# A change to a kernel

A Trainium2 kernel in raw Bass. Each change is traced through the code before it is run; then its result is given, and at the end why.

## The inputs

From the reference program:

~~~python
kernel_name = 'mk_hybrid_d2_jaxref_r8_174a96'
~~~

The reference program's inputs, by name, type and shape:

~~~text
L0_attn_a_x: float32 [2, 1024, 128]
L0_attn_a_Wq: float32 [1024, 128]
L0_attn_a_Wk: float32 [256, 128]
L0_attn_a_Wv: float32 [256, 128]
L0_attn_a_Wo: float32 [128, 1024]
L0_attn_a_qA: float32 [8, 128]
L0_attn_a_qB: float32 [1024, 8]
L0_attn_a_kA: float32 [8, 128]
L0_attn_a_kB: float32 [256, 8]
L0_attn_a_vA: float32 [8, 128]
L0_attn_a_vB: float32 [256, 8]
L0_attn_a_oA: float32 [8, 1024]
L0_attn_a_oB: float32 [128, 8]
L0_attn_b_Wq: float32 [128, 128]
L0_attn_b_bq: float32 [128]
L0_attn_b_Wk: float32 [128, 128]
L0_attn_b_bk: float32 [128]
L0_attn_b_Wv: float32 [128, 128]
L0_attn_b_bv: float32 [128]
L0_attn_b_Wo: float32 [128, 128]
L0_attn_b_bo: float32 [128]
L0_ffn_gate_query: float32 [16, 128]
L0_ffn_log_temp: float32 []
L0_ffn_w1: float32 [16, 128, 512]
L0_ffn_b1: float32 [16, 512]
L0_ffn_w2: float32 [16, 512, 128]
L0_ffn_b2: float32 [16, 128]
L1_attn_a_Wq: float32 [128, 128]
L1_attn_a_Wk: float32 [128, 128]
L1_attn_a_Wv: float32 [128, 128]
L1_attn_a_Wo: float32 [128, 128]
L1_attn_b_time_decay: float32 [128]
L1_attn_b_time_first: float32 [128]
L1_attn_b_time_mix_k: float32 [1, 1, 128]
L1_attn_b_time_mix_v: float32 [1, 1, 128]
L1_attn_b_time_mix_r: float32 [1, 1, 128]
L1_attn_b_W_key: float32 [128, 128]
L1_attn_b_W_value: float32 [128, 128]
L1_attn_b_W_receptance: float32 [128, 128]
L1_attn_b_W_output: float32 [128, 128]
L1_ffn_ln1_w: float32 [128]
L1_ffn_c_attn_w: float32 [128, 384]
L1_ffn_c_proj_w: float32 [128, 128]
L1_ffn_ln2_w: float32 [128]
L1_ffn_router_w: float32 [128, 8]
L1_ffn_w1: float32 [128, 2048]
L1_ffn_w2: float32 [2048, 128]
~~~

## The kernel

This version passes the check below. Parts that the changes do not touch are left out, as marked.

~~~python
from contextlib import ExitStack, contextmanager
import concourse.bass as bass
from concourse import mybir
import numpy as np
F32 = mybir.dt.float32
U32 = mybir.dt.uint32
BF16 = mybir.dt.bfloat16
F32R = mybir.dt.float32r
ALU = mybir.AluOpType
ACT = mybir.ActivationFunctionType
AX = mybir.AxisListType.X
P = 128
B, T = 2, 1024
NT = T // P
TT = B * NT
N = B * T
HALF = 512
MASKED = -1.0e30
NQ, NKV, HD, RANK = 16, 4, 64, 8
REP = NQ // NKV
LORA_SCALE = 16 / RANK
NH, HD8 = 16, 8
L0B_SCALE = 1.0 / np.sqrt(HD8 * 2.0) / 1.5
E0, DFF0, CAP, SINK = 16, 512, 32, 6
POOL_SLOTS = 3
LN_SERIES = 0.01
E1, F1, TOPK = 8, 256, 2
# ... lines 28 to 32 left out
    def sb(self, name, shape, dt=F32):
        self.names[name] = self.names.get(name, 0) + 1
        if self.names[name] > 1:
            name = f"{name}_{self.names[name]}"
        return self.ctx.enter_context(self.nc.sbuf_tensor(name, shape, dt))
# ... lines 38 to 43 left out
    S.nc.multi_engine_barrier(list(S.nc.engines), sems_to_clear=range(min(nums), max(nums) + 1))
# ... lines 45 to 56 left out
def layer_norm(S, src, loads=(), casts=()):
    with phase(S, 10) as (block, (dve_done, var_ready, std_ready, xn_ready, tp_ready, tp_read, src_landed, constants_landed, landed,
                                  cast)):
        if loads:
            @block.sync
            def _(sp):
                for n, (to, at) in enumerate(loads):
                    sp.dma_start(to, at).then_inc((src_landed, constants_landed, landed)[min(n, 2)], 16)
# ... lines 65 to 68 left out
        def _(dve):
# ... lines 70 to 86 left out
            for to, at in casts:
                dve.tensor_copy(to, at).then_inc(cast, 1)
# ... lines 89 to 109 left out
        self.chains, self.dst, self.bias, self.add_scale, self.rows = chains, dst, bias, add_scale, rows
        self.func, self.scale, self.row_bias = func, scale, row_bias
def products(S, units):
    on_dve = [u.add_scale is not None or u.row_bias is not None or (n % 2 == 0 and u.func is None) for n, u in enumerate(units)]
    before = [sum(on_dve[:n + 1]) for n in range(len(units))]
    def used(u):
        return max(sl.stop for sl, _ in u.chains)
    with phase(S, 3) as (block, (bank_ready, dve_read, act_read)):
        @block.tensor
        def _(pe):
            for n, u in enumerate(units):
                if n >= 4:
                    if on_dve[n - 4]:
                        pe.wait_ge(dve_read, before[n - 4])
                    else:
                        pe.wait_ge(act_read, n - 3 - before[n - 4])
# ... lines 126 to 130 left out
        def _(dve):
            for n, u in enumerate(units):
# ... lines 133 to 138 left out
                elif u.row_bias is not None:
                    dve.tensor_tensor(u.dst.rearrange("p (t c) -> p t c", c=P), bank.rearrange("p (t c) -> p t c", c=P),
                                      u.row_bias.unsqueeze(1).to_broadcast([P, HALF // P, P]), ALU.add).then_inc(dve_read, 1)
# ... lines 142 to 157 left out
def channel_units(S, w, dst, src=None, bias=None, func=None, scale=None):
# ... lines 159 to 161 left out
def token_units(S, w, dst, src=None, add_scale=None, bias=None):
    src = S.XTf if src is None else src
    units = []
# ... lines 165 to 169 left out
def passage(S, src, turn=None, pre=(), add=None, post=None, wcol=None, Y=None, to=None, loads=(), split=None):
    G, PS, eps = TT // 4, S.PS, 1e-5
    units = [u for g in range(G) for u in post[g]] if post else []
    per = len(units) // G
    widths = {}
    if split:
        parts, keys = split
        widths = {(g, n): min(HALF, w - g * HALF) for g in range(2) for n, w in enumerate((T, keys)) if w > g * HALF}
    on_dve = [u.row_bias is not None or n % per == per - 1 or divmod(n, per) in widths for n, u in enumerate(units)]
    before = [sum(on_dve[:n + 1]) for n in range(len(units))]
# ... lines 180 to 183 left out
    to = to or (lambda g: S.XTf[:, g * HALF:(g + 1) * HALF])
# ... lines 185 to 190 left out
    with phase(S, 19) as (block, (in_turned, in_copied, pre_ready, pre_read, stats_done, var_ready, std_ready, rstd_ready, y_done,
                                  xn_ready, tp_ready, tp_read, post_ready, dve_read, act_read, landed, part_done, rest_done,
                                  stored)):
        if loads or split:
            @block.sync
            def _(sp):
                for dst, at in loads:
                    sp.dma_start(dst, at).then_inc(landed, 16)
                for i in range(3 if split else 0):
                    for n, w in enumerate((T, keys)):
                        sp.wait_ge(part_done, max(part_no[g, n, i] for g in range(2) if (g, n) in widths))
                        for home in homes(S, 0, n, i, keys, True):
                            sp.dma_start(home.rearrange("d h t -> h d t"), parts[:, n, i, 0:w]).then_inc(stored, 16)
# ... lines 204 to 210 stand in the diff
                if g >= 2:
                    pe.wait_ge(in_copied, g - 1)
                for k in range(4):
                    m = pe.transpose(PS[:, g % 2, k * P:(k + 1) * P], turn[0][:, 4 * g + k, :], S.ident[:])
                m.then_inc(in_turned, 1)
            def first(g):
# ... lines 217 to 233 left out
            def last(g):
                pe.wait_ge(tp_read, g + 1)
                for n in range(per * g, per * (g + 1)):
                    if n >= 4:
                        if on_dve[n - 4]:
                            pe.wait_ge(dve_read, before[n - 4])
                        else:
                            pe.wait_ge(act_read, n - 3 - before[n - 4])
# ... lines 242 to 258 left out
        def _(act):
# ... lines 260 to 265 left out
            for g in range(G + 3):
# ... lines 267 to 272 left out
                if 0 <= g - 2 < G:
                    act.wait_ge(tp_ready, g - 1)
                    act.activation(to(g - 2), PS[:, g % 2, :], ACT.Copy, scale=1.0 if wcol is None else wcol).then_inc(tp_read, 1)
                if units and 0 <= g - 3 < G:
# ... lines 277 to 282 left out
                    for k, n, i in part_order if split else ():
                        if (k, i) in (((0, 0),), ((1, 0), (0, 1)), ((0, 2), (1, 1)), ((1, 2),))[g - 3]:
# ... lines 285 to 289 left out
                            else:
                                if i == 1:
                                    act.wait_ge(dve_read, before[per * k + n])
# ... lines 293 to 296 left out
        def _(dve):
# ... lines 298 to 327 left out
            for n, u in enumerate(units):
# ... lines 329 to 332 left out
                if on_dve[n]:
# ... lines 334 to 340 left out
                    elif u.row_bias is not None:
                        dve.tensor_tensor(u.dst.rearrange("p (t c) -> p t c", c=P), bank.rearrange("p (t c) -> p t c", c=P),
                                          u.row_bias.unsqueeze(1).to_broadcast([P, HALF // P, P]), ALU.add).then_inc(dve_read, 1)
                    else:
                        dve.tensor_copy(u.dst, bank).then_inc(dve_read, 1)
        @block.gpsimd
        def _(pool):
            for g in range(G if Y is not None else 0):
                pool.wait_ge(rstd_ready, g + 1)
# ... lines 350 to 363 stand in the diff
    out = []
    for side in range(2):
        js = range(4 * side, 4 * side + 4)
        for kt in range(nk(js[-1])):
            out.append((side, kt, P * next(n for n, j in enumerate(js) if nk(j) > kt)))
    return out
PBUFS, LAG = 4, 2
# ... lines 371 to 377 stand in the diff
    steps = [[] for _ in range(ng * nu + LAG + 5)]
    def spread(events, s0, n):
        for k, e in enumerate(events):
            steps[s0 + k * n // len(events)].append(e)
    if use_max:
        first, second = row_jobs(nk)
# ... lines 384 to 390 stand in the diff
                spread(jobs, s0, nu)
                steps[s0 + nu].append(whole)
            elif g >= lead:
                late = 2 if g == lead else -3
                spread(jobs, s0 + late, nu - 3 - late)
                steps[s0 + nu - 3].append(whole)
            elif second:
                rest = jobs[len(first):]
# ... lines 399 to 406 left out
    units = units_of(nk)
    for g in range(ng):
        for side in range(2):
# ... lines 410 to 413 left out
def four_heads(S, Q, K, V, AO, nk, tri, use_max, SLOTS):
    units, PS, nu, ng = units_of(nk), S.PS, len(units_of(nk)), B * NH // 4
    lead = 0 if not use_max else 2 if nu < 4 else 1
    steps = side_jobs(ng, nu, nk, use_max, lead)
    order = [e for events in steps for e in events]
    number = {e: n for n, e in enumerate(order)}
    turns = [e for e in order if e[0] == "turn"]
    turn_at = {e: k for k, e in enumerate(turns)}
# ... lines 422 to 440 stand in the diff
        return HALF - units[U % nu][2] <= HALF // 2
    visits = [0]
    for U in range(total):
        visits.append(visits[-1] + (1 if narrow(U) else 2))
    with phase(S, 26) as (block, sems):
        (cols_ready, exp_done, masked, pv_done, evicted, job_ready, job_read, split_done, c_split, c_copied,
         summed, part_done, rest_done, zeroed, v_ready, ones_set, stored) = sems[:17]
        loaded, c_loaded, half_landed = sems[17:21], sems[21:25], sems[25]
        def spare(e, w):
            return PS[:, ring[number[e] % len(ring)], 0:w]
# ... lines 451 to 459 stand in the diff
                b, h0 = divmod(4 * g, NH)
                if g >= SLOTS:
# ... lines 462 to 491 stand in the diff
                        sp.wait_ge(part_done, 2 * i + n + 1)
                        for to in homes(S, 1, n, i, keys, use_max):
# ... lines 494 to 501 stand in the diff
                if e[1] < lead:
                    load_c(e)
                    if e[2] == (0,):
                        load_group(lead)
            for g in range(SLOTS if lead == 2 else 1 + sum(e[2] == (0,) for e in turns), SLOTS):
                load_group(g)
            store_batch()
            for g in range(ng):
# ... lines 510 to 514 left out
                if lead < 2 and g + SLOTS < ng:
                    load_group(g + SLOTS)
        @block.tensor
        def _(pe):
            def cols(U, h):
                (g, u), n = divmod(U, nu), visits[U] + h
                side, kt, c0 = units[u]
                if h == 0 and u == 0:
                    pe.wait_ge(loaded[g % SLOTS], per_group * (g // SLOTS + 1))
# ... lines 524 to 543 stand in the diff
                side, kt, c0 = units[u]
                b, h0 = divmod(4 * g, NH)
# ... lines 546 to 552 stand in the diff
                for i in range(4):
                    m = pe.matmul(PS[32 * i:32 * (i + 1), 7, c0:HALF], S.Vx[:, NT * b + kt, h0 + i, :],
                                  S.Pt[:, U % PBUFS, i, c0:HALF], start=kt == 0, stop=u == last_unit(units, side),
                                  skip_group_check=True)
                m.then_inc(pv_done, 1)
            def scores(e):
# ... lines 559 to 573 stand in the diff
                    if j == 3:
                        m = hide(bank[:, 3 * P:].unsqueeze(1))
                elif kind == "tail":
                    piece(i, j, 0, HALF, T, True)
                    m = hide(bank[:, 3 * P:].unsqueeze(1))
                elif kind == "three":
                    k0 = (j - 2) * P
                    piece(i, j, 0, k0, k0 + 3 * P, True)
# ... lines 582 to 611 left out
            for s, events in enumerate(steps):
                U = s - 1
# ... lines 614 to 625 left out
        def evict(eng, V):
            (g, u), side = divmod(V, nu), units[V % nu][0]
            if u == last_unit(units, side):
                out = 2 * g + side
                eng.wait_ge(pv_done, V + 1)
                if out >= 2:
                    eng.wait_ge(job_read, number["divide", (out - 2) // 2, out % 2] + 1)
# ... lines 633 to 637 left out
        def _(act):
            def parts(i):
                for n in range(2):
                    if i:
                        act.wait_ge(rest_done, 2 * (i - 1) + n + 1)
                    act.activation(S.parts[:, n, i, 0:part_width[n]], chunks[n], ACT.Copy).then_inc(part_done, 1)
            for s in range(1, total + LAG + 2):
                U = s - 1
                if use_max and U in second_batch:
                    parts(second_batch[U])
                for half in range(1 if U < total and narrow(U) else 2):
                    if U < total:
                        side, kt, c0 = units[U % nu]
                        if U >= PBUFS and half == 0:
                            act.wait_ge(pv_done, U - PBUFS + 1)
# ... lines 653 to 660 left out
                        act.activation(S.Pt[:, U % PBUFS, 2 * half:2 * half + 2, c0:HALF], PS[:, bank:bank + 2, c0:HALF], ACT.Exp).then_inc(exp_done, 1)
# ... lines 662 to 664 left out
        def _(pool):
# ... lines 666 to 668 left out
            for b in range(B):
                pool.tensor_copy(S.Vx[:, NT * b:NT * (b + 1), :, 0:HD8], V[:, b].rearrange("p t (h e) -> p t h e", e=HD8)).then_inc(v_ready, 1)
            for U in range(total):
                if use_max and U in second_batch:
                    i = second_batch[U]
                    for n in range(2 if i < 2 else 0):
                        pool.wait_ge(part_done, 2 * i + n + 1)
# ... lines 676 to 682 stand in the diff
                                       channel_multiplier=-1).then_inc(masked, 1)
        @block.vector
        def _(dve):
            own = Chain(dve, split_done)
            def split_shift(e):
                k, g, sides = turn_at[e], e[1], e[2]
                dve.wait_ge(job_read, last_rows[e] + 1)
                if 1 in sides and nk(NT - 1) > 1:
# ... lines 691 to 699 stand in the diff
                dve.tensor_copy(out[:, 2], x).then_inc(c_split, 1)
            for s, events in enumerate(steps):
                V = s - 1 - LAG
                if not use_max and 0 <= V < total:
                    evict(dve, V)
                if not use_max and s - 1 in second_batch:
# ... lines 706 to 714 left out
                for e in events:
                    n, (what, g, job) = number[e], e
                    if what == "rows":
                        kind, heads, j = job
                        i = heads[0]
                        dve.wait_ge(job_ready, n + 1)
                        best = S.nmax[:, g % 2]
                        if kind == "full":
                            scores, out = spare(e, HALF), best[:, i, j:j + 1]
                        elif kind == "tail":
                            scores, out = spare(e, HALF), best[:, i, 11:12]
                        elif kind == "three":
                            at = j if j < 4 else j + 4
                            scores, out = spare(e, 3 * P), best[:, i, at:at + 1]
# ... lines 729 to 735 stand in the diff
                        for t in turns:
                            if last_rows[t] == n:
                                split_shift(t)
                    elif what == "turn":
                        k = turn_at[e]
                        dve.wait_ge(job_ready, n + 1)
                        if k >= 2:
                            dve.wait_ge(c_loaded[turns[k - 2][1] % SLOTS], c_landed(turns[k - 2]))
                        dve.tensor_copy(S.ct[0:48 * len(job), k % 2, :], c_psum(e)).then_inc(c_copied, 1)
                        dve.wait_ge(c_copied, k + 1)
                        dve.sem_inc(job_read, 1)
                    else:
# ... lines 748 to 752 left out
                        dve.reciprocal(inv, bank[:, :, :, HD8]).then_inc(summed, 1)
                        dve.wait_ge(summed, out + 1)
                        t0 = NT * b + 4 * side
                        dve.tensor_tensor(AO[:, t0:t0 + 4, HD8 * h0:HD8 * (h0 + 4)].rearrange("p t (i d) -> p t i d", d=HD8),
                                          bank[:, :, :, 0:HD8], inv.unsqueeze(3).to_broadcast([P, 4, 4, HD8]),
                                          ALU.mult).then_inc(job_read, 1)
def narrow_attention(S, Q, K, V, nk, tri, use_max):
# ... lines 760 to 766 stand in the diff
        AO = K.rearrange("p (t c) -> p t c", c=P)
        four_heads(S, Q, K, V.rearrange("p (b t c) -> p b t c", b=B, c=P), AO, nk, tri, use_max, SLOTS)
        S.ctx = outer
    return AO, Q
# ... lines 771 to 775 left out
def wide_jobs():
    rope = [[("rope", w, u) for u in range(6)] for w in range(WINDOWS)] + [[None] * 6]
    total, at = WINDOWS * STEPS, {-1: [("lora", 0, 0)] + rope[0][:3]}
    for w in range(WINDOWS):
        (u3, u4, u5), (n0, n1, n2, n3) = rope[w][3:], rope[w + 1][:4]
        value, out = ("value", w + 1) if w + 1 < WINDOWS else None, [("out", w - 1, i) for i in range(2)]
        if w == 0:
            jobs = {1: u3, 5: ("value", 0), 6: value, 7: u4, 11: u5, 15: n0, 19: n1, 23: n2, 27: n3, 31: ("lora", 0, 1)}
        elif w % 2:
            jobs = {1: u4, 5: u5, 9: ("lora", w // B + 1, 0) if value else None, 11: n0, 15: value, 16: out[0], 17: out[1],
                    19: n1, 23: n2, 27: n3}
        else:
            jobs = {1: u4, 5: u5, 9: n0, 13: value, 15: out[0], 17: out[1], 19: n1, 23: n2, 27: n3, 31: ("lora", w // B, 1)}
# ... lines 789 to 793 left out
def wide_heads(S, D, R):
    PS, total, x = S.PS, WINDOWS * STEPS, split_b(S.XTf)
    at = wide_jobs()
    order = [job for s in sorted(at) for job in at[s]]
    number, step_of = {job: n for n, job in enumerate(order)}, {job: s for s in at for job in at[s]}
    lead = len(at[-1])
    units = [job[1:3] for job in order if job[0] == "rope"]
# ... lines 801 to 818 left out
    def targets(u):
# ... lines 820 to 823 left out
        halves, h0 = (slice(0, HD), slice(HD, P)), REP * b + k // 2 * 2 - 2
        return [(halves[i], R.Qw[halves[i], h0 + i, n], R.Qw[halves[1 - i], h0 + i, n]) for i in range(2)]
    def low_parts(u):
        return sum(len(targets(n)) for n in range(u + 1))
# ... lines 828 to 832 left out
    with phase(S, 18) as (block, (rows_ready, max_done, exp_done, inv_done, pool_normed, act_normed, turned, act_copied,
                                  dve_copied, pv_done, o_read, job_ready, job_read, summed, hi_done, lo_done,
                                  w_loaded, o_loaded)):
        def scores(s):
            return PS[:, 2 * (s % 2):2 * (s % 2) + 2, :].rearrange("p a c -> p (a c)")
        @block.sync
        def _(sp):
            for g in range(1, NKV):
# ... lines 841 to 844 left out
                sp.wait_ge(job_ready, number["out", 2 * g - 1, 1] + 1)
# ... lines 846 to 848 left out
        def _(pe):
            def spare(job):
                n, bank = number[job], bank_of(job)
                before = [m for m in range(n) if bank_of(order[m]) == bank]
                if before:
                    pe.wait_ge(job_read, before[-1] + 1)
                if job[0] == "lora":
                    _, g, part = job
                    if g:
                        pe.wait_ge(*((o_loaded, 32 * g) if part else (w_loaded, 32 * g)))
                    if part == 0:
                        for i, (c0, c1) in enumerate(((0, 256), (256, 384), (384, 448))):
                            m = pe.matmul(PS[:, bank, c0:c1], R.la[:, i, :], R.lb[:, c0:c1], start=True, stop=True)
                    else:
                        for i in range(2):
                            m = pe.matmul(PS[:, bank, i * P:(i + 1) * P], R.oa[:, i * P:(i + 1) * P], R.ob[:], start=True, stop=True)
                elif job[0] == "rope":
                    pe.wait_ge(job_read, number["lora", job[1] // B, 0] + 1)
                    m = pe.matmul(PS[:, bank, :], columns(job), x[:, job[1] % B, job[2] % 2 * HALF:(job[2] % 2 + 1) * HALF],
                                  start=True, stop=True)
                elif job[0] == "value":
                    for k in range(NT):
                        m = pe.matmul(PS[:, bank, k * HD:(k + 1) * HD], x[:, job[1] % B, k * P:(k + 1) * P], R.W[:, 384:448],
                                      start=True, stop=True)
                else:
                    _, w, part = job
                    pe.wait_ge(job_read, number["lora", w // B, 1] + 1)
                    pe.wait_ge(o_read, 4 * (w + 1))
                    for k in range(4):
                        for i in range(2):
                            m = pe.matmul(PS[:, bank, k * P:(k + 1) * P], R.OT[:, i, (4 * part + k) * P:(4 * part + k + 1) * P],
                                          R.wo[:, i, :], start=i == 0, stop=i == 1)
                m.then_inc(job_ready, 1)
            for s in range(-1, total + NT + LATE + 3):
# ... lines 883 to 910 left out
                for v in (t - 2, t - 1) if 0 < t <= total and t % 2 == 0 else ():
# ... lines 912 to 914 left out
                    if v % STEPS == 0:
                        pe.wait_ge(job_read, number["value", v // STEPS] + 1)
# ... lines 917 to 926 left out
        def _(act):
            def high(u):
                act.wait_ge(summed, u + 1)
                for rows, hi, lo in targets(u):
                    ins = act.activation(hi, R.t_cos[rows, u % 3, :], ACT.Copy)
# ... lines 932 to 957 left out
        def _(dve):
            def turn_part(job, blocks):
                u = unit_no[job[1:]]
                for i in blocks:
                    src, to = slice(32 * i, 32 * i + 32), slice(32 * (i ^ 1), 32 * (i ^ 1) + 32)
                    ins = dve.scalar_tensor_tensor(R.t_sin[to, u % 3, :], PS[src, bank_of(job), :], scale_of(job),
                                                   R.sinT[src, job[2] % 2 * HALF:(job[2] % 2 + 1) * HALF], ALU.mult, ALU.mult)
                return ins
            def read(job):
                bank = bank_of(job)
                dve.wait_ge(job_ready, number[job] + 1)
                if job[0] == "lora":
# ... lines 970 to 973 left out
                    ins = dve.scalar_tensor_tensor(dst, PS[:, bank, 0:(448, 256)[part]], LORA_SCALE, dst, ALU.mult, ALU.add)
# ... lines 975 to 982 left out
                elif job[0] == "value":
                    ins = dve.tensor_copy(R.V[:, job[1] % B, :, :].rearrange("p t c -> p (t c)"), PS[:, bank, :])
                else:
# ... lines 986 to 988 left out
                    ins = dve.scalar_tensor_tensor(dst, PS[:, bank, :], 1.0, dst, ALU.mult, ALU.add)
# ... lines 990 to 1042 left out
        self.V = S.sb("l0a_v", [P, B, NT, HD])
# ... lines 1044 to 1054 left out
def attention_l0a(S, D, loads, casts):
    with ExitStack() as ctx:
        outer, S.ctx = S.ctx, ctx
        R = Wide(S)
        layer_norm(S, S.X, casts=casts, loads=loads[:2] + [
            (R.W[:], D["l0a_w"][0]), (R.lb[:], D["l0a_lb"][0]), (R.la[:], D["l0a_la"]), (R.cosT[:], D["rope_cos"]),
            (R.sinT[:], D["rope_sin"]), (R.wo[:], D["l0a_wo"][0]), (R.oa[:], D["l0a_oa"][0]), (R.ob[:], D["l0a_ob"])] + loads[2:])
        wide_heads(S, D, R)
        S.ctx = outer
def moe_l0(S, D, post, keys=None):
    with ExitStack() as ctx:
        outer, S.ctx = S.ctx, ctx
        tA, dA = S.sb("snk_t", [P, NT, B * E0]), S.sb("snk_d", [P, NT, B * E0])
        R = B * E0
# ... lines 1069 to 1073 left out
        IB = S.sb("idx_b", [P, R * CAP])
        diag = S.sb("diag_tmp", [P, 2, P])
# ... lines 1076 to 1089 left out
        PS = S.PS
# ... lines 1091 to 1258 left out
        with phase(S, 6) as (block, (up_ready, up_read, turned, gelu_done, eo_ready, eo_read)):
            @block.tensor
            def _(pe):
# ... lines 1262 to 1278 left out
                def down(q):
# ... lines 1280 to 1282 left out
                    for b in range(B):
                        for f in range(4):
                            for i in range(4):
                                c0 = B * CAP * (i % 2) + CAP * b
                                m = pe.matmul(PS[CAP * i:CAP * (i + 1), 4 + q % 2, b * P:(b + 1) * P],
                                              H[:, (2 * q + i // 2) % 4, f, c0:c0 + CAP], W2[:, 4 * q + i, f, :], start=f == 0, stop=f == 3,
                                              skip_group_check=True)
# ... lines 1290 to 1330 left out
        units = []
# ... lines 1332 to 1338 left out
        parts = W2.rearrange("p e f c -> p (e f c)").bitcast(BF16)[:, 0:2 * 3 * T].rearrange("p (n i t) -> p n i t", n=2, i=3)
        passage(S, S.X, pre=units, post=post, split=keys and (parts, keys))
        S.ctx = outer
def attention_l0b(S, D):
    with ExitStack() as ctx:
        outer, S.ctx = S.ctx, ctx
        Q, K, V = S.qkv
# ... lines 1346 to 1349 left out
        with ExitStack() as S.ctx:
            sq = S.sb("l0b_sq", [P, 4, NT, P])
            norm, half_bo = S.sb("l0b_norm", [P, 4, NT, NH]), S.sb("l0b_half_bo", [P, P])
            parts = S.sb("l0b_parts", [P, 2, 3, T], BF16)
# ... lines 1354 to 1356 left out
            with phase(S, 13) as (block, (squared, summed, rooted, inverse, done, divided, turned, copied, halved, part_done,
# ... lines 1358 to 1383 left out
                def _(dve):
# ... lines 1385 to 1390 left out
                    for c, (x, out) in enumerate(chunks):
# ... lines 1392 to 1396 left out
                        heads = x.rearrange("p t (h e) -> p t h e", e=HD8)
# ... lines 1398 to 1400 left out
                    for i in range(2):
                        dve.wait_ge(part_done, part_no[1, i])
                        keys = chunks[1][1]
# ... lines 1404 to 1422 left out
        S.ctx = ctx
        turn = narrow_attention(S, Q, K, V, lambda j: j + 1, "diag", False)
        passage(S, S.X, turn=turn, pre=token_units(S, w["o"], S.X, src=turn[1], add_scale=0.5))
        S.ctx = outer
def channel_qkv(S, q, k, v):
    Q, K, V = S.qkv
    return by_group(channel_units(S, q, Q, scale=HD8 ** -0.5), channel_units(S, k, K),
                    token_units(S, v, V.rearrange("p (t c) -> p t c", c=P)))
# ... lines 1431 to 1435 left out
def enter_l1(S, turn, pre):
    w = S.w["c_attn"]
    with ExitStack() as ctx:
        outer, S.ctx = S.ctx, ctx
        parts = S.sb("first_parts", [P, 2, 3, T], BF16)
        passage(S, S.X, turn=turn, pre=pre, Y=S.Y, wcol=S.ln1[:], post=channel_qkv(S, *(w[:, i * P:(i + 1) * P] for i in range(3))),
                split=(parts, T))
        S.ctx = outer
def block_l1(S, D):
    with ExitStack() as ctx:
        outer, S.ctx = S.ctx, ctx
        turn = narrow_attention(S, *S.qkv, lambda j: j + 1, "diag", True)
        pairs = E1 // 2
# ... lines 1449 to 1451 left out
        passage(S, S.Y, turn=turn, pre=token_units(S, S.w["c_proj"], S.Y, src=turn[1], add_scale=1.0), wcol=S.ln2[:], loads=loads)
        moe_l1(S, W1, W2, S.Y)
        S.ctx = outer
def moe_l1(S, W1, W2, Y):
# ... lines 1456 to 1460 left out
    PS = S.PS
    psr = PS[:, 7, 0:TT * E1].rearrange("p (t e) -> p t e", e=E1)
    with phase(S, 8) as (block, (routed, shifted, exped, done, h_ready, gelu_done, y_ready, y_read)):
# ... lines 1464 to 1507 left out
        def _(dve):
# ... lines 1509 to 1513 left out
            dve.tensor_tensor(lo[:], psr, wide(mx[:].unsqueeze(2)), ALU.subtract).then_inc(shifted, 1)
# ... lines 1515 to 1542 left out
def rwkv(S, D):
    with ExitStack() as ctx:
        outer, S.ctx = S.ctx, ctx
# ... lines 1546 to 1553 left out
        passage(S, S.X, add=S.Y, to=lambda g: Xs[:, g // 2, 1 + g % 2 * HALF:1 + (g % 2 + 1) * HALF])
# ... lines 1555 to 1639 left out
                        for c in range(B):
                            act.wait_ge(r_ready, c + 1)
                            act.activation(gate[:, c], banks(0, c), ACT.Sigmoid).then_inc(gated, 1)
        enter_l1(S, None, token_units(S, S.w["rwkv"]["o"], S.X, src=out.rearrange("p b t -> p (b t)"), add_scale=1.0))
# ... lines 1644 to 1651 stand in the diff
        S = Stage(nc, ctx)
        S.X, S.XN = S.sb("x_res", [P, TT, P]), S.sb("x_norm", [P, TT, P])
        S.XTf = S.sb("x_norm_t", [P, N])
        S.stats, S.mv, S.rstd = S.sb("ln_stats", [P, TT, 6]), S.sb("ln_mv", [P, TT, 2]), S.sb("ln_rstd", [P, 2, TT])
        S.PS = ctx.enter_context(nc.psum_tensor("psum_banks", [P, 8, HALF], F32))
        packed, c0, at = S.sb("packed", [P, sum(w for _, w in PACKED)]), 0, {}
        for name, w in PACKED:
            at[name], c0 = packed[:, c0:c0 + w], c0 + w
# ... lines 1660 to 1680 stand in the diff
        attention_l0b(S, D)
        enter_l1(S, *attention_l1a(S, D))
        block_l1(S, D)
        rwkv(S, D)
        block_l1(S, D)
        with phase(S, 2) as (block, (added, stored)):
# ... lines 1687 to 1692 left out
            def _(sp):
                for g in range(4):
                    four = slice(4 * g, 4 * g + 4)
                    sp.wait_ge(added, g + 1)
                    sp.dma_start(out.rearrange(by_token, p=P)[:, four, :], S.X[:, four, :]).then_inc(stored, 16)
                sp.wait_ge(stored, 16 * 4)
def layouts(i):
    f = np.float32
    D = {"x": i["L0_attn_a_x"].reshape(N, P)}
    tr = np.transpose
# ... lines 1703 to 1707 left out
    def per_group(q, k, v):
        return np.stack([np.concatenate([tr(q[c[0]]), tr(k[c[1]]), tr(v[c[2]])], axis=1) for c in cols])
# ... lines 1710 to 1718 left out
        D[n] = tr(i[src]) if src else i["L1_ffn_c_proj_w"]
# ... lines 1720 to 1722 left out
    D["ln1"], D["ln2"] = i["L1_ffn_ln1_w"].reshape(P, 1), i["L1_ffn_ln2_w"].reshape(P, 1)
    D["tmix"] = np.stack([i[f"L1_attn_b_time_mix_{x}"].reshape(P) for x in "kvr"], axis=1)
    D["tdecay"], D["tfirst"] = i["L1_attn_b_time_decay"].reshape(P, 1), i["L1_attn_b_time_first"].reshape(P, 1)
    D["l0f_w1"] = i["L0_ffn_w1"].reshape(4, 4, P, DFF0)
    D["l0f_w2"] = i["L0_ffn_w2"].reshape(4, 4, DFF0, P)
    D["l0f_b1"] = i["L0_ffn_b1"]
    D["l0f_b2"] = i["L0_ffn_b2"].reshape(4, 4, P)
# ... lines 1730 to 1737 stand in the diff
    inv = (f(1) / np.power(f(10000.0), np.arange(0, HD, 2, dtype=f) / f(HD))).astype(f)
    ang = np.arange(T, dtype=f)[:, None] * inv[None, :]
    c, s = tr(np.cos(ang)), tr(np.sin(ang))
    D["rope_cos"], D["rope_sin"] = np.concatenate([c] * 4), np.concatenate([s, -s] * 2)
    D["packed"] = np.concatenate([D.pop(n) for n, w in PACKED], axis=1)
    return {n: np.ascontiguousarray(a) for n, a in D.items()}
# ... lines 1744 to 1748 left out
    D = {n: nc.dram_tensor(f"in_{n}", a.shape, mybir.dt.from_np(a.dtype), kind="ExternalInput").ap()
         for n, a in arrays.items()}
# ... lines 1751 to 1754 left out
~~~

## The check

Each version is built for the chip and then run in the instruction-level simulator with its race detector on. The run must end, and the outputs must be finite and agree with the reference within bounds. A version can fail by a data race, a semaphore race, a deadlock, NaN or inf, wrong values, a read of memory that it has not written, or a refusal by the build. The simulator fills memory that was never written with NaN and refuses most reads of bytes that still belong to an earlier tile.

## Change 1, to the kernel above

~~~diff
--- before.py
+++ after.py
@@ -204,7 +204,7 @@
                 if loads:
                     sp.wait_ge(landed, 16 * len(loads))
                 if split:
-                    sp.wait_ge(stored, 16 * 6)
+                    sp.wait_ge(stored, 16 * 9)
         @block.tensor
         def _(pe):
             def turn_in(g):
@@ -350,14 +350,11 @@
                 for t in range(4 * g, 4 * g + 4):
                     pool.tensor_scalar(Y[:, t, :], src[:, t, :], S.mv[:, t, 0:1], S.rstd[:, 0, t:t + 1],
                                        ALU.subtract, ALU.mult).then_inc(y_done, 1)
-def short_keys(S, b, keys):
-    return S.k_parts[b, :, :, 0:NH * keys].rearrange("d j (h t) -> d j h t", t=keys)
 def homes(S, b, n, i, keys, use_max):
     if n == 0:
         return [S.q_parts[b, i]]
-    if use_max:
-        return [short_keys(S, b, keys)[:, i]]
-    return [S.k_eight[b, c] for c in ((0, 1, 2), (3, 4, 5), (6, 7))[i]]
+    copies = ((0, 1, 2), (3, 4), (5,)) if use_max else ((0, 1, 2), (3, 4, 5), (6, 7))
+    return [S.k_eight[b, c, :, :, 0:keys] for c in copies[i]]
 def by_group(*lists):
     return list(zip(*lists))
 def units_of(nk):
@@ -371,7 +368,7 @@
 def row_jobs(nk):
     if nk(NT - 1) == 1:
         return [("window", (i,), side) for side in range(2) for i in range(4)], []
-    return ([("quads", (a, a + 1), 0) for a in (0, 2)] + [("pairs", (i,), 1) for i in range(4)]
+    return ([("quads", (a, a + 2), 0) for a in (0, 1)] + [("pairs", (i,), 1) for i in range(4)]
             + [(kind, (i,), j) for kind, j in (("three", 2), ("full", 3)) for i in range(4)],
             [(kind, (i,), j) for kind, j in (("full", 4), ("full", 5), ("three", 6), ("full", 6), ("full", 7), ("tail", 7)) for i in range(4)])
 def side_jobs(ng, nu, nk, use_max, lead):
@@ -384,7 +381,7 @@
         for g in range(ng):
             jobs = [("rows", g, job) for job in first + second]
             if g == 0:
-                jobs = sorted(jobs[:len(first)], key=lambda e: e[2][1][0] >= 2) + jobs[len(first):]
+                jobs = sorted(jobs[:len(first)], key=lambda e: e[2][1][-1] >= 2) + jobs[len(first):]
             whole = ("turn", g, (0, 1))
             s0 = 1 + (g - lead) * nu
             if g >= lead and not second:
@@ -422,19 +419,23 @@
     first, second = row_jobs(nk)
     last_rows = {e: number["rows", e[1], (second if second and e[2][-1] else first)[-1]] for e in turns}
     pairs, ring = (2, (4, 5, 6)) if use_max else (3, (6,))
-    rows_of_stack, per_group, per_batch = (75, 64, 96) if use_max else (64, 128, 176)
+    products_of, rows_of_stack, per_batch = (48, 51, 144) if use_max else (64, 64, 176)
+    parts_of_q = ((0, 3), (24, 2), (40, 1)) if use_max else ((0, 3), (24, 3), (48, 2))
+    per_group = 16 * 2 * (1 + len(parts_of_q))
     keys = P * nk(NT - 1)
     total = ng * nu
     second_batch = {(0, 1, 2)[i] if nu < 4 else (1, 4, 7)[i]: i for i in range(3)}
     part_width = (T, keys)
     chunks = [split_b(x)[:, 1, 0:w] for x, w in zip((Q, K), part_width)]
+    def cut_on_pool(unit):
+        return tri == "diag" and meets(unit)
     def masked_units(U):
-        return sum(meets(units[V % nu]) for V in range(U + 1))
+        return sum(cut_on_pool(units[V % nu]) for V in range(U + 1))
     def meets(unit):
         side, kt, _ = unit
         return tri == "window" or 4 * side <= kt < 4 * side + 4
     def transfers_of_c(e):
-        return 1 if len(e[2]) == 2 else 4
+        return 2 if len(e[2]) == 2 else 4
     def c_landed(e):
         return 16 * sum(transfers_of_c(f) for f in turns[:turn_at[e] + 1] if f[1] % SLOTS == e[1] % SLOTS)
     def narrow(U):
@@ -451,9 +452,9 @@
         def c_psum(e):
             return spare(e, 64)[0:48 * len(e[2]), :].bitcast(BF16)
         def slot(g, i):
-            return 4 * (g % SLOTS) + i if use_max else 2 * (g % SLOTS) + i // 2
-        def stack(i):
-            return slice(0, rows_of_stack) if use_max else slice(64 * (i % 2), 64 * (i % 2) + rows_of_stack)
+            return 2 * (g % SLOTS) + i // 2
+        def stack(i, rows=rows_of_stack):
+            return slice(64 * (i % 2), 64 * (i % 2) + rows)
         @block.sync
         def _(sp):
             def load_group(g):
@@ -462,30 +463,28 @@
                     sp.wait_ge(cols_ready, visits[nu * (g - SLOTS + 1)])
                 if b:
                     sp.wait_ge(stored, per_batch)
-                at = slice(slot(g, 0), slot(g, 3) + 1)
-                for i in range(0 if use_max else 2):
-                    heads = slice(h0 + i, h0 + i + 3, 2)
-                    sp.dma_start(S.Kst[stack(i), at, :],
-                                 S.k_eight[b, :, :, heads, 0:keys].rearrange("c d h t -> (c d) h t")).then_inc(loaded[g % SLOTS], 16)
-                    for r0, parts in ((0, 3), (24, 3), (48, 2)):
-                        sp.dma_start(S.Qst[64 * i + r0:64 * i + r0 + HD8 * parts, at, :],
-                                     S.q_parts[b, 0:parts, :, heads, :].rearrange("j d h t -> (j d) h t")).then_inc(loaded[g % SLOTS], 16)
-                for i0, i1 in () if not use_max else ((0, 2), (2, 4)) if g == 0 else ((0, 4),):
+                for i0, i1 in ((0, 2), (2, 4)) if use_max and g == 0 else ((0, 4),):
                     landing = half_landed if i1 == 2 else loaded[g % SLOTS]
-                    at, heads = slice(slot(g, i0), slot(g, i1 - 1) + 1), slice(h0 + i0, h0 + i1)
-                    k_rows = short_keys(S, b, keys)[:, :, heads, :].rearrange("d j h t -> (d j) h t")
-                    q_rows = S.q_parts[b, :, :, heads, :].rearrange("j d h t -> (j d) h t")
-                    for copy in range(3):
-                        sp.dma_start(S.Kst[24 * copy:24 * (copy + 1), at, :], k_rows).then_inc(landing, 16)
-                    sp.dma_start(S.Qst[0:72, at, :], q_rows.unsqueeze(1).to_broadcast([24, 3, i1 - i0, T])).then_inc(landing, 16)
+                    at = slice(slot(g, i0), slot(g, i1 - 1) + 1)
+                    for i in range(2):
+                        heads = slice(h0 + i0 + i, h0 + i1, 2)
+                        sp.dma_start(S.Kst[stack(i, products_of), at, :],
+                                     S.k_eight[b, 0:products_of // HD8, :, heads, 0:keys].rearrange("c d h t -> (c d) h t")).then_inc(landing, 16)
+                        for r0, parts in parts_of_q:
+                            sp.dma_start(S.Qst[64 * i + r0:64 * i + r0 + HD8 * parts, at, :],
+                                         S.q_parts[b, 0:parts, :, heads, :].rearrange("j d h t -> (j d) h t")).then_inc(landing, 16)
             def load_c(e):
                 k, g, sides = turn_at[e], e[1], e[2]
                 sp.wait_ge(c_copied, k + 1)
                 at, to = slice(slot(g, 0), slot(g, 3) + 1), slice(HALF * sides[0], HALF * (sides[-1] + 1))
                 if len(sides) == 2:
-                    sp.dma_start(S.Qst[72:75, at, to], S.ct[0:96, k % 2, :]).then_inc(c_loaded[g % SLOTS], 16)
-                for i in range(4 if len(sides) == 1 else 0):
-                    sp.dma_start(S.Qst[72:75, slot(g, i), to], S.ct[12 * i:12 * (i + 1), k % 2, :]).then_inc(c_loaded[g % SLOTS], 16)
+                    for i in range(2):
+                        sp.dma_start(S.Qst[64 * i + products_of:64 * i + rows_of_stack, at, to],
+                                     S.ct[48 * i:48 * (i + 1), k % 2, :]).then_inc(c_loaded[g % SLOTS], 16)
+                for n in range(4 if len(sides) == 1 else 0):
+                    i = n // 2 + 2 * (n % 2)
+                    sp.dma_start(S.Qst[64 * (i % 2) + products_of:64 * (i % 2) + rows_of_stack, slot(g, i), to],
+                                 S.ct[12 * n:12 * (n + 1), k % 2, :]).then_inc(c_loaded[g % SLOTS], 16)
             def store_batch():
                 for i in range(3):
                     for n in range(2):
@@ -494,8 +493,9 @@
                             sp.dma_start(to.rearrange("d h t -> h d t"), S.parts[:, n, i, 0:part_width[n]]).then_inc(stored, 16)
             load_group(0)
             if use_max:
-                for row in range(72, 75):
-                    sp.dma_start(S.Kst[row:row + 1, :, :], S.ones_b[0:4 * SLOTS * keys // P, :]).then_inc(ones_set, 16)
+                for i in range(2):
+                    sp.dma_start(S.Kst[64 * i + products_of:64 * i + rows_of_stack, :, :].rearrange("p s (n c) -> p (s n) c", c=P),
+                                 S.ones_b[0:3, :].unsqueeze(1).to_broadcast([3, 2 * SLOTS * keys // P, P])).then_inc(ones_set, 16)
             for g in range(1, SLOTS if lead == 2 else 1):
                 load_group(g)
             for e in turns:
@@ -524,20 +524,21 @@
                 if h == 0 and use_max and kt == 0:
                     pe.wait_ge(c_loaded[g % SLOTS], c_landed(next(e for e in turns if e[1] == g and side in e[2])))
                     if U == 0:
-                        pe.wait_ge(ones_set, 48)
+                        pe.wait_ge(ones_set, 32)
                 if n >= pairs:
                     pe.wait_ge(exp_done, n - pairs + 1)
-                masks = use_max and meets(units[u])
-                c1 = HALF if tri == "window" else c0 + P
                 for i in range(2 * h, 4 if narrow(U) else 2 * h + 2):
                     bank = 2 * (n % pairs) + i % 2
                     to = slice(i // 2 * (HALF - c0), (i // 2 + 1) * (HALF - c0)) if narrow(U) else slice(c0, HALF)
                     m = pe.matmul(PS[:, bank, to], S.Kst[stack(i), slot(g, i), kt * P:(kt + 1) * P],
-                                  S.Qst[stack(i), slot(g, i), side * HALF + c0:(side + 1) * HALF], start=True, stop=not masks,
-                                  skip_group_check=True)
-                    if masks:
-                        m = pe.matmul(PS[:, bank, to.start:to.start + c1 - c0], S.ident_b[:], S.tri_k[:, 0:c1 - c0], start=False,
-                                      stop=True, skip_group_check=True)
+                                  S.Qst[stack(i), slot(g, i), side * HALF + c0:(side + 1) * HALF], start=True,
+                                  stop=tri != "window", skip_group_check=True)
+                for r in range(2 if tri == "window" else 0):
+                    for i in range(2 * h, 2 * h + 2):
+                        rows = stack(i, 64)
+                        m = pe.matmul(PS[:, 2 * (n % pairs) + i % 2, :].rearrange("p (n c) -> p n c", c=P), S.behind[rows, r, :],
+                                      S.before[rows, r, :].unsqueeze(1).to_broadcast([64, 4, P]), start=False, stop=r == 1,
+                                      skip_group_check=True)
                 m.then_inc(cols_ready, 1)
             def values(U):
                 g, u = divmod(U, nu)
@@ -546,7 +547,7 @@
                 pe.wait_ge(exp_done, visits[U + 1])
                 if u == 0 and h0 == 0:
                     pe.wait_ge(v_ready, b + 1)
-                if not use_max and meets(units[u]):
+                if cut_on_pool(units[u]):
                     pe.wait_ge(masked, masked_units(U))
                 if kt == 0 and U:
                     pe.wait_ge(evicted, 2 * g + side)
@@ -559,15 +560,19 @@
                 _, g, (kind, heads, j) = e
                 if number[e] == 0:
                     pe.wait_ge(half_landed, per_group)
-                elif order[number[e] - 1][:2] != ("rows", g) or (g == 0 and heads[0] == 2):
+                elif order[number[e] - 1][:2] != ("rows", g) or (g == 0 and heads[-1] >= 2):
                     pe.wait_ge(loaded[g % SLOTS], per_group * (g // SLOTS + 1))
                 bank = spare(e, HALF)
                 def piece(i, jq, at, k0, k1, first):
-                    return pe.matmul(bank[:, at:at + k1 - k0], S.Qst[0:72, slot(g, i), jq * P:(jq + 1) * P],
-                                     S.Kst[0:72, slot(g, i), k0:k1], start=first, stop=False, skip_group_check=True)
+                    rows = stack(i, products_of)
+                    return pe.matmul(bank[:, at:at + k1 - k0], S.Qst[rows, slot(g, i), jq * P:(jq + 1) * P],
+                                     S.Kst[rows, slot(g, i), k0:k1], start=first, stop=False, skip_group_check=True)
                 def hide(out):
-                    return pe.matmul(out, S.ident_b[:], S.tri_q[:].unsqueeze(1).to_broadcast([P, out.shape[1], P]), start=False,
-                                     stop=True, skip_group_check=True)
+                    rows = stack(heads[0], 64)
+                    for r in range(2):
+                        ins = pe.matmul(out, S.before[rows, r, :], S.behind[rows, r, :].unsqueeze(1).to_broadcast([64, out.shape[1], P]),
+                                        start=False, stop=r == 1, skip_group_check=True)
+                    return ins
                 i = heads[0]
                 if kind == "full":
                     m = piece(i, j, 0, 0, HALF, True)
@@ -676,7 +681,7 @@
                         x = chunks[n]
                         pool.tensor_tensor(x, x, S.parts[:, n, i, 0:part_width[n]], ALU.subtract).then_inc(rest_done, 1)
                 side, kt, c0 = units[U % nu]
-                if not use_max and meets(units[U % nu]):
+                if cut_on_pool(units[U % nu]):
                     pool.wait_ge(exp_done, visits[U + 1])
                     block_of = S.Pt[:, U % PBUFS, :, c0:c0 + P]
                     pool.affine_select(block_of, block_of, pattern=[[0, 4], [1, P]], compare_op=ALU.is_ge, fill=0.0, base=0,
@@ -691,9 +696,10 @@
                     later = S.nmax[:, g % 2, :, 4:8]
                     own.link(dve.tensor_tensor(later, later, S.nmax[:, g % 2, :, 8:12], ALU.min))
                 x = S.nmax[:, g % 2, :, 4 * sides[0]:4 * sides[-1] + 4]
+                x = x.rearrange("p (k i) j -> p i k j", i=2)
                 out = S.cs[:, k % 2, 0:48 * len(sides)]
-                out = (out.rearrange("p (a i j) -> p a i j", a=3, i=4) if len(sides) == 2
-                       else out.rearrange("p (i a j) -> p a i j", a=3, i=4))
+                out = (out.rearrange("p (i a k j) -> p a i k j", i=2, a=3, k=2) if len(sides) == 2
+                       else out.rearrange("p (i k a j) -> p a i k j", i=2, a=3, k=2))
                 for a in range(2):
                     own.link(dve.tensor_copy(out[:, a], x))
                     own.link(dve.tensor_tensor(x, x, out[:, a], ALU.subtract))
@@ -729,7 +735,7 @@
                         elif kind == "pairs":
                             scores, out = spare(e, HALF).rearrange("p (n k) -> p n k", n=2), best[:, i, 1:10:8]
                         elif kind == "quads":
-                            scores, out = spare(e, HALF).rearrange("p (m n k) -> p m n k", m=2, n=2), best[:, i:i + 2, 0:9:8]
+                            scores, out = spare(e, HALF).rearrange("p (m n k) -> p m n k", m=2, n=2), best[:, i:i + 3:2, 0:9:8]
                         else:
                             scores, out = spare(e, HALF).rearrange("p (n k) -> p n k", n=4), best[:, i, 4 * j:4 * j + 4]
                         dve.tensor_reduce(out, scores, AX, ALU.max, negate=True).then_inc(job_read, 1)
@@ -760,7 +766,7 @@
     with ExitStack() as ctx:
         outer, S.ctx = S.ctx, ctx
         SLOTS = 4 if len(units_of(nk)) < 4 else 3
-        S.Qst, S.Kst = S.sb("q_stack", [P, 4 * SLOTS, T], BF16), S.sb("k_stack", [P, 4 * SLOTS, P * nk(NT - 1)], BF16)
+        S.Qst, S.Kst = S.sb("q_stack", [P, 2 * SLOTS, T], BF16), S.sb("k_stack", [P, 2 * SLOTS, P * nk(NT - 1)], BF16)
         S.Vx, S.parts = S.sb("v_ones", [P, TT, NH, 32]), S.sb("parts", [P, 2, 3, T], BF16)
         S.Pt, S.Oc, S.rinv = S.sb("probs", [P, PBUFS, 4, HALF]), S.sb("o_sum", [P, 2, HALF]), S.sb("sum_inv", [P, 2, 4, 4])
         S.nmax, S.cs, S.ct = S.sb("neg_max4", [P, 2, 4, 12]), S.sb("c_split4", [P, 2, 96], BF16), S.sb("c_turned4", [P, 2, P], BF16)
@@ -1644,8 +1650,8 @@
         S.ctx = outer
 SQUARES = ["l0b_q", "l0b_k", "l0b_v", "l0b_o", "l1a_q", "l1a_k", "l1a_v", "l1a_o", "c_proj",
            "rw_k", "rw_v", "rw_r", "rw_o"]
-PACKED = [(n, P) for n in SQUARES + ["ident", "hidden", "hidden_t", "group", "ones"]] + [
-    ("c_attn", 3 * P), ("router", E1), ("gq", E0), ("ln1", 1), ("ln2", 1), ("tmix", 3),
+PACKED = [(n, P) for n in SQUARES + ["ident", "group", "ones"]] + [
+    ("before", 2 * P), ("behind", 2 * P), ("c_attn", 3 * P), ("router", E1), ("gq", E0), ("ln1", 1), ("ln2", 1), ("tmix", 3),
     ("tdecay", 1), ("tfirst", 1), ("iota", T), ("tokid", NT)]
 def program(nc, D, out):
     with ExitStack() as ctx:
@@ -1660,21 +1666,20 @@
         S.ident, S.group, S.ones, S.iota, S.tokid = (at[x] for x in ("ident", "group", "ones", "iota", "tokid"))
         S.ln1, S.ln2, S.tmix, S.tdecay, S.tfirst = (at[x] for x in ("ln1", "ln2", "tmix", "tdecay", "tfirst"))
         S.gq = at["gq"]
-        S.ident_b, S.ones_b, S.tri_q = (S.sb(x, [P, P], BF16) for x in ("ident_b", "ones_b", "tri_q"))
-        S.tri_k = S.sb("tri_k", [P, HALF], BF16)
+        S.ident_b, S.ones_b = (S.sb(x, [P, P], BF16) for x in ("ident_b", "ones_b"))
+        S.before, S.behind = (S.sb(x, [P, 2, P], BF16) for x in ("before", "behind"))
         S.w = {"L0_attn_b": {x: at[f"l0b_{x}"] for x in "qkvo"}, "L1_attn_a": {x: at[f"l1a_{x}"] for x in "qkvo"},
                "c_attn": at["c_attn"], "c_proj": at["c_proj"], "router": at["router"],
                "rwkv": {x: at[f"rw_{x}"] for x in "kvro"}}
         S.b_rows = S.sb("b_rows", [P, 4, P])
         S.ltemp = S.sb("ltemp", [P, 1])
         S.q_parts = nc.dram_tensor("q_parts", (B, 3, HD8, NH, T), BF16).ap()
-        S.k_parts = nc.dram_tensor("k_parts", (B, HD8, 3, NH * T), BF16).ap()
         S.k_eight = nc.dram_tensor("k_eight", (B, 8, HD8, NH, T), BF16).ap()
         by_token = "(t p) c -> p t c"
         attention_l0a(S, D, [(S.X[:], D["x"].rearrange(by_token, p=P)), (packed[:], D["packed"]),
                              (S.b_rows[:], D["b_rows"].to_broadcast([P, 4, P])), (S.ltemp[:], D["ltemp"].to_broadcast([P, 1]))],
-                      [(S.ident_b[:], S.ident[:]), (S.ones_b[:], S.ones[:]), (S.tri_q[:], at["hidden"]),
-                       (S.tri_k.rearrange("p (r q) -> p r q", q=P), at["hidden_t"].unsqueeze(1).to_broadcast([P, 4, P]))])
+                      [(S.ident_b[:], S.ident[:]), (S.ones_b[:], S.ones[:]),
+                       (S.before.rearrange("p r q -> p (r q)"), at["before"]), (S.behind.rearrange("p r q -> p (r q)"), at["behind"])])
         S.QKV, S.Y = S.sb("qkv", [P, 3 * N]), S.sb("l1f_y", [P, TT, P])
         S.qkv = [S.QKV[:, i * N:(i + 1) * N] for i in range(3)]
         layer_norm(S, S.X)
@@ -1730,8 +1735,9 @@
     D["l1f_w1"] = tr(i["L1_ffn_w1"].reshape(P, E1 // 2, 2 * F1), (1, 0, 2))
     D["l1f_w2"] = i["L1_ffn_w2"].reshape(E1 // 2, 2 * F1, P)
     D["ident"], D["ones"] = np.eye(P, dtype=f), np.ones((P, P), f)
-    hidden = np.where(np.arange(P)[None, :] > np.arange(P)[:, None], f(MASKED), f(0))
-    D["hidden"], D["hidden_t"] = hidden, np.ascontiguousarray(tr(hidden))
+    edge = (np.arange(P)[:, None] % 64 + 64 * np.arange(2)[None, :] + 1)[:, :, None]
+    D["before"] = (np.arange(P) < edge).astype(f).reshape(P, 2 * P)
+    D["behind"] = np.where(np.arange(P) >= edge, f(MASKED), f(0)).reshape(P, 2 * P)
     D["group"] = np.kron(np.eye(NH, dtype=f), np.ones((HD8, HD8), f))
     D["iota"] = np.tile(np.arange(T, dtype=f), (P, 1))
     D["tokid"] = (np.arange(P)[:, None] + P * np.arange(NT)[None, :]).astype(f)
~~~

### Trace

1. Hunks in diff order.
- `passage`: `stored` wait goes from 16*6 to 16*9.
- `homes`: `short_keys` goes; keys now go to `S.k_eight[b, c, :, :, 0:keys]` in 3, 2 and 1 copies when `use_max`.
- `row_jobs` and `side_jobs`: quads pair heads (0,2) and (1,3), and the sort key becomes the last head.
- `four_heads` constants: `products_of`, `rows_of_stack`, `per_batch`, `parts_of_q`, `per_group`, `cut_on_pool`, and 2 transfers per whole turn.
- `slot`, `stack`, `load_group`, `load_c`, ones DMAs: two heads per slot, at partitions 0 and 64.
- `cols`: window mask becomes two K=64 matmuls per head; the diag mask moves to Pool.
- `values` and Pool: `masked` is now used for diag with max.
- `scores`: `piece` and `hide` use a 64-row half.
- `split_shift`, quads reduce: new head order.
- `Qst`/`Kst` shrink to 2*SLOTS; `hidden*` and `tri_*` are replaced by `before`/`behind`.

2. Do the stores count right? With `use_max`, q gives one home for each of 3 parts, k gives 3+2+1 = 6, so 9 DMAs and 144. `16 * 9` and `per_batch` 144 agree. Without max the count is 3+8 = 11, and 176 stands. The call for l0b's first batch is in lines left out, so the `keys` it passes is unseen; in `four_heads` it is 1024.

3. Do the product rows match? K rows 0..47 come from copies 0..5: k0,k0,k0,k1,k1,k2. Q rows: (0,3) gives q0,q1,q2; (24,2) gives q0,q1; (40,1) gives q0. The products are k0q0, k0q1, k0q2, k1q0, k1q1, k2q0. The three dropped are the smallest, near fp32 rounding. The row jobs and columns use the same six. Values stay close.

4. `load_group`, group 0 with max: i0,i1=(0,2): `at` is slot 0, heads h0 then h0+1; (2,4): slot 1, heads h0+2 then h0+3 (`slice(h0+3, h0+4, 2)` has one member). Each half issues 2*(1+3)=8 DMAs, 128 on `half_landed` and 128 on `loaded[0]`; `per_group` is 128. A later group has (0,4): heads h0,h0+2 on half 0 and h0+1,h0+3 on half 64, slots 0,1 of the group, again 128. Group SLOTS waits for 256 on `loaded[0]`. Head i is then read at `slot` 2*(g%SLOTS)+i//2, half i%2. Consistent. The last batch-1 group uses heads 12..15, in bounds.

5. Does the first row job read before its data? The group 0 sort puts jobs whose last head is below 2 first: pairs 0, pairs 1, three 0, and so on. Number 0 is pairs 0 and waits for `half_landed` 128, which covers heads 0 and 1. Quads (0,2) and (1,3) have last head 2 or 3, so `heads[-1] >= 2` makes them wait for `loaded[0]`. The last of `first` is still full, head 3, so `last_rows` holds. In the window case the heads are single, and both sides of heads 0,1 come first.

6. Ones rows: `Kst[64*i+48:64*i+51]` shaped [3, 2*SLOTS*keys/128, 128] against `ones_b[0:3]` broadcast to the same shape. For keys 1024 that is 48 blocks, for keys 128 it is 8. Two DMAs make 32, the value waited for. Group loads write only 48 rows per half, so ones survive reloads.

7. Shift rows. Whole turn: `out` is (i a k j), 2*3*2*8 = 96; x as "p (k i) j -> p i k j" makes head 2k+i. After the transpose, rows 48i..48i+47 hold (a,k,j), and `load_c` writes them to [3, 2 slots, 1024]: 6144 elements on both sides. One side: (i k a j), 48 rows, block n = 2i+k. `i = n // 2 + 2 * (n % 2)` gives heads 0,2,1,3 for n 0..3, matching slot and half. Counts: 2 transfers or 4, and `c_landed` uses the same function, so DVE's reuse wait on `ct` covers both DMAs. The vector operands have three free dimensions, as in the AO product.

8. Mask algebra. Edge e runs over 1..128 across 64 rows and r=0,1, and each half of partitions has the same set. Columns: `behind` stationary over k and `before` moving over q give MASKED times the count of e with q<e<=k, so k-q for k>q and 0 otherwise. Rows: `before` stationary over q, `behind` moving over k, the same sum. The lowest value is about -1.27e32, finite; unmasked entries get exact zeros.

9. Flags and banks. Window has c0=0 and is not narrow; each head owns a bank, start=True covers 512 columns, then the masks accumulate with start=False onto set bits. The PSUM page of the Trainium skill says different row tiles may not write one bank together. Columns: bank parity equals i%2, which is also the row half; narrow units put heads 0,2 together and 1,3 together. Quads now pair equal halves, and `hide` takes `stack(heads[0], 64)`, the same half. Pieces with K=48 or 51 start at 0 or 64 and stay in their half. The quads matmul loop is left out; the printed reduce expects heads i and i+2, and `best[:, i:i + 3:2, 0:9:8]` has shape [P,2,2]. The tensor engine page has matmuls finishing in program order, so `cols_ready` on the last mask covers both banks.

10. Diag on Pool with max. Pool waits `exp_done` for visits[U+1], clips `Pt`, increments `masked`; PE waits `masked_units(U)`; ACT's reuse waits `pv_done`. Could this close a cycle? Pool at U=4 waits `part_done` 3, which ACT makes at U=4 after `rest_done` 1 from Pool's U=1; Pool gets there after masks of U<=3, which need `exp_done` only. ACT at U=4 needs pv of U=0, which needs mask 0. These waits run one way within a U or point to smaller U; no cycle.

11. Is exp before the clip safe? Masked keys are excluded from the row maximum, so a hidden score more than about 88 above it would give inf in `Pt`. The select then writes 0.0 there rather than multiplying, so nothing propagates through the printed code. Score magnitudes are not printed.

12. Constants: `edge` is (128,2,1), both arrays reshape to [128,256], and PACKED says 2*P. `at["before"]` is cast into [P,2,P] in the first phase, from the landed `packed`. Four casts remain. Global SBUF grows by 1024 B for packed and falls by 256 B in bf16: 768 B net. In narrow attention the stacks shrink by far more. The totals of the wide and expert phases cannot be formed. No printed line still names `short_keys`, `k_parts`, `tri_q` or `tri_k`.

13. Reloads: `load_group` for g>=SLOTS still waits `cols_ready` of the old group, whose row jobs came earlier on PE. Batch 1 loads wait `stored` 144 after the nine stores are issued.

14. Forecast: nothing traced fails. The riskiest new access is the clip of `Pt` by Pool under `use_max`, closed by `pe.wait_ge(masked, masked_units(U))`. Left over are inf on the way from unmasked exponents and the 768 B of growth. A pass is expected.

Verdict before the run: it passes the check (chance of passing: 79 in 100).

### Result

The version passed the check. It also gave the right result on a Trainium2 chip.

## Why change 1 passed

A near version produced NaN or inf:

~~~text
NonfiniteError: dt.float32@psum_banks_set:[[4096, 128], [1, 1024]]_acted has 1534 nonfinite elements, 1.17034912109375%
~~~

From that version to this one:

~~~diff
--- before.py
+++ after.py
@@ -428,6 +428,8 @@
     part_width = (T, keys)
     chunks = [split_b(x)[:, 1, 0:w] for x, w in zip((Q, K), part_width)]
+    def cut_on_pool(unit):
+        return tri == "diag" and meets(unit)
     def masked_units(U):
-        return sum(meets(units[V % nu]) for V in range(U + 1))
+        return sum(cut_on_pool(units[V % nu]) for V in range(U + 1))
     def meets(unit):
         side, kt, _ = unit
@@ -530,6 +532,12 @@
                     to = slice(i // 2 * (HALF - c0), (i // 2 + 1) * (HALF - c0)) if narrow(U) else slice(c0, HALF)
                     m = pe.matmul(PS[:, bank, to], S.Kst[stack(i), slot(g, i), kt * P:(kt + 1) * P],
-                                  S.Qst[stack(i), slot(g, i), side * HALF + c0:(side + 1) * HALF], start=True, stop=True,
-                                  skip_group_check=True)
+                                  S.Qst[stack(i), slot(g, i), side * HALF + c0:(side + 1) * HALF], start=True,
+                                  stop=tri != "window", skip_group_check=True)
+                for r in range(2 if tri == "window" else 0):
+                    for i in range(2 * h, 2 * h + 2):
+                        rows = stack(i, 64)
+                        m = pe.matmul(PS[:, 2 * (n % pairs) + i % 2, :].rearrange("p (n c) -> p n c", c=P), S.behind[rows, r, :],
+                                      S.before[rows, r, :].unsqueeze(1).to_broadcast([64, 4, P]), start=False, stop=r == 1,
+                                      skip_group_check=True)
                 m.then_inc(cols_ready, 1)
             def values(U):
@@ -540,5 +548,5 @@
                 if u == 0 and h0 == 0:
                     pe.wait_ge(v_ready, b + 1)
-                if meets(units[u]):
+                if cut_on_pool(units[u]):
                     pe.wait_ge(masked, masked_units(U))
                 if kt == 0 and U:
@@ -674,10 +682,9 @@
                         pool.tensor_tensor(x, x, S.parts[:, n, i, 0:part_width[n]], ALU.subtract).then_inc(rest_done, 1)
                 side, kt, c0 = units[U % nu]
-                if meets(units[U % nu]):
+                if cut_on_pool(units[U % nu]):
                     pool.wait_ge(exp_done, visits[U + 1])
-                    blocks = 4 if tri == "window" else 1
-                    block_of = S.Pt[:, U % PBUFS, :, c0:c0 + blocks * P].rearrange("p i (n c) -> p i n c", c=P)
-                    pool.affine_select(block_of, block_of, pattern=[[0, 4], [0, blocks], [1, P]], compare_op=ALU.is_ge, fill=0.0,
-                                       base=0, channel_multiplier=-1).then_inc(masked, 1)
+                    block_of = S.Pt[:, U % PBUFS, :, c0:c0 + P]
+                    pool.affine_select(block_of, block_of, pattern=[[0, 4], [1, P]], compare_op=ALU.is_ge, fill=0.0, base=0,
+                                       channel_multiplier=-1).then_inc(masked, 1)
         @block.vector
         def _(dve):
~~~

The easiest break is `ACT.Exp` reading scores whose hidden keys are not yet hidden. The row jobs apply `hide`, so a hidden key is left out of the maximum and its score may lie far above it. The printed check fails a version for NaN or inf, and the message shows that the simulator refuses them in an intermediate result, so a later clip to 0.0 comes too late.

The near version masked window units only in Pool's `affine_select`, after `exp_done`. Its message names `psum_banks` with `_acted` and the pattern `[1, 1024]`. That fits `PS[:, bank:bank + 2, c0:HALF]` at c0=0, two banks of 512; 1534 of 131072 elements is 1.17%. It names no unit, but the lines that differ leave the diag units as they were and change only window units, and with them changed the run passes, so the fault was in a window unit.

This version adds, for `tri == "window"`, two matmuls of `S.behind` against `S.before` before `cols_ready`. They add MASKED times k-q where k>q, down to -1.27e32, so Exp gives 0. `cut_on_pool` then leaves only "diag" units to Pool. With `use_max` the diag clip still follows Exp, and stays finite only because these inputs' scores stay in range; that bound comes from the run, not from a printed line.

The rule is from the printed check and the message.

The trace in hindsight. The forecast was right. Step 8 and step 9 hold the deciding facts: the window mask is finite and accumulates before `cols_ready`. No step ties them to Exp.

Step 11 is false as a closing: "The select then writes 0.0 there rather than multiplying, so nothing propagates". The near run was refused at the Exp result, before any select mattered. Step 14 kept that doubt but closed its riskiest access with `pe.wait_ge(masked, masked_units(U))`, which orders Pool and PE and bounds nothing.

The other recounted numbers hold: 144, 128, 32, 6144, 768 B. The result settles both doubts step 14 left, inf from unmasked diag scores for these inputs, and space. Step 9 rested on a quads loop left out, step 2 on an unseen call.

To carry over. When a causal mask moves from before an exponential to after it, while the row maximum still excludes hidden keys, check that the unmasked score minus that maximum cannot overflow, because a checker that inspects intermediates rejects the inf even if a later select overwrites it.
